# Last product tile fed by SBUF-to-SBUF row copies, with a shorter replicate ring and shared MLP buffers

A Trainium2 kernel in raw Bass, reviewed for correctness before it was run.

## The reference

~~~python
import numpy as np
import jax
import jax.numpy as jnp
def _softmax(x, axis=-1):
    return jax.nn.softmax(x, axis=axis)
def _gelu(x):
    return jax.nn.gelu(x, approximate=True)
def _silu(x):
    return jax.nn.silu(x)
def _sigmoid(x):
    return jax.nn.sigmoid(x)
def _layernorm(x, axis=-1, eps=1e-05):
    m = jnp.mean(x, axis=axis, keepdims=True)
    v = jnp.var(x, axis=axis, keepdims=True)
    return (x - m) / jnp.sqrt(v + eps)
def _scatter_add(tgt, idx, src, axis=0):
    return tgt.at[idx].add(src)
def _segment_sum(src, seg, n):
    return jax.ops.segment_sum(src, seg, n)
kernel_name = 'mk_dlrm_tower_d1_rec_r8_f91a1b'
def setup_inputs(seed: int=0):
    np.random.seed(seed)
    _w = jnp.asarray
    def _rec_inputs():
        import jax
        import jax.numpy as jnp
        _tk = jax.random.key(seed)
        dense_ctx = jax.random.normal(jax.random.fold_in(_tk, 190), (2048, 16), jnp.float32)
        ids = jnp.stack([jax.random.randint(jax.random.fold_in(_tk, 200 + f), (2048,), 0, v, jnp.int32) for f, v in enumerate([1000, 1000, 125000, 12500, 12500, 1000, 125000, 12500, 125000, 12500, 1000, 1250, 125000, 125000, 1000, 12500, 125000, 1000, 1250, 1250, 125000, 125000, 12500, 12500, 1000, 1000, 125000, 1250, 125000, 125000, 12500, 12500, 1000, 125000, 1000, 125000, 12500, 1000, 12500])], axis=1)
        tbl_0 = 0.05 * jax.random.normal(jax.random.fold_in(_tk, 500 + 0), (1000, 16), jnp.float32)
        tbl_1 = 0.05 * jax.random.normal(jax.random.fold_in(_tk, 500 + 1), (1000, 16), jnp.float32)
        tbl_2 = 0.05 * jax.random.normal(jax.random.fold_in(_tk, 500 + 2), (125000, 16), jnp.float32)
        tbl_3 = 0.05 * jax.random.normal(jax.random.fold_in(_tk, 500 + 3), (12500, 16), jnp.float32)
        tbl_4 = 0.05 * jax.random.normal(jax.random.fold_in(_tk, 500 + 4), (12500, 16), jnp.float32)
        tbl_5 = 0.05 * jax.random.normal(jax.random.fold_in(_tk, 500 + 5), (1000, 16), jnp.float32)
        tbl_6 = 0.05 * jax.random.normal(jax.random.fold_in(_tk, 500 + 6), (125000, 16), jnp.float32)
        tbl_7 = 0.05 * jax.random.normal(jax.random.fold_in(_tk, 500 + 7), (12500, 16), jnp.float32)
        tbl_8 = 0.05 * jax.random.normal(jax.random.fold_in(_tk, 500 + 8), (125000, 16), jnp.float32)
        tbl_9 = 0.05 * jax.random.normal(jax.random.fold_in(_tk, 500 + 9), (12500, 16), jnp.float32)
        tbl_10 = 0.05 * jax.random.normal(jax.random.fold_in(_tk, 500 + 10), (1000, 16), jnp.float32)
        tbl_11 = 0.05 * jax.random.normal(jax.random.fold_in(_tk, 500 + 11), (1250, 16), jnp.float32)
        tbl_12 = 0.05 * jax.random.normal(jax.random.fold_in(_tk, 500 + 12), (125000, 16), jnp.float32)
        tbl_13 = 0.05 * jax.random.normal(jax.random.fold_in(_tk, 500 + 13), (125000, 16), jnp.float32)
        tbl_14 = 0.05 * jax.random.normal(jax.random.fold_in(_tk, 500 + 14), (1000, 16), jnp.float32)
        tbl_15 = 0.05 * jax.random.normal(jax.random.fold_in(_tk, 500 + 15), (12500, 16), jnp.float32)
        tbl_16 = 0.05 * jax.random.normal(jax.random.fold_in(_tk, 500 + 16), (125000, 16), jnp.float32)
        tbl_17 = 0.05 * jax.random.normal(jax.random.fold_in(_tk, 500 + 17), (1000, 16), jnp.float32)
        tbl_18 = 0.05 * jax.random.normal(jax.random.fold_in(_tk, 500 + 18), (1250, 16), jnp.float32)
        tbl_19 = 0.05 * jax.random.normal(jax.random.fold_in(_tk, 500 + 19), (1250, 16), jnp.float32)
        tbl_20 = 0.05 * jax.random.normal(jax.random.fold_in(_tk, 500 + 20), (125000, 16), jnp.float32)
        tbl_21 = 0.05 * jax.random.normal(jax.random.fold_in(_tk, 500 + 21), (125000, 16), jnp.float32)
        tbl_22 = 0.05 * jax.random.normal(jax.random.fold_in(_tk, 500 + 22), (12500, 16), jnp.float32)
        tbl_23 = 0.05 * jax.random.normal(jax.random.fold_in(_tk, 500 + 23), (12500, 16), jnp.float32)
        tbl_24 = 0.05 * jax.random.normal(jax.random.fold_in(_tk, 500 + 24), (1000, 16), jnp.float32)
        tbl_25 = 0.05 * jax.random.normal(jax.random.fold_in(_tk, 500 + 25), (1000, 16), jnp.float32)
        tbl_26 = 0.05 * jax.random.normal(jax.random.fold_in(_tk, 500 + 26), (125000, 16), jnp.float32)
        tbl_27 = 0.05 * jax.random.normal(jax.random.fold_in(_tk, 500 + 27), (1250, 16), jnp.float32)
        tbl_28 = 0.05 * jax.random.normal(jax.random.fold_in(_tk, 500 + 28), (125000, 16), jnp.float32)
        tbl_29 = 0.05 * jax.random.normal(jax.random.fold_in(_tk, 500 + 29), (125000, 16), jnp.float32)
        tbl_30 = 0.05 * jax.random.normal(jax.random.fold_in(_tk, 500 + 30), (12500, 16), jnp.float32)
        tbl_31 = 0.05 * jax.random.normal(jax.random.fold_in(_tk, 500 + 31), (12500, 16), jnp.float32)
        tbl_32 = 0.05 * jax.random.normal(jax.random.fold_in(_tk, 500 + 32), (1000, 16), jnp.float32)
        tbl_33 = 0.05 * jax.random.normal(jax.random.fold_in(_tk, 500 + 33), (125000, 16), jnp.float32)
        tbl_34 = 0.05 * jax.random.normal(jax.random.fold_in(_tk, 500 + 34), (1000, 16), jnp.float32)
        tbl_35 = 0.05 * jax.random.normal(jax.random.fold_in(_tk, 500 + 35), (125000, 16), jnp.float32)
        tbl_36 = 0.05 * jax.random.normal(jax.random.fold_in(_tk, 500 + 36), (12500, 16), jnp.float32)
        tbl_37 = 0.05 * jax.random.normal(jax.random.fold_in(_tk, 500 + 37), (1000, 16), jnp.float32)
        tbl_38 = 0.05 * jax.random.normal(jax.random.fold_in(_tk, 500 + 38), (12500, 16), jnp.float32)
        _rk = jax.random.fold_in(_tk, 7)
        W_top1 = 0.0606339 * jax.random.normal(jax.random.fold_in(_tk, 801), (272, 512), jnp.float32)
        W_top2 = 0.0441942 * jax.random.normal(jax.random.fold_in(_tk, 802), (512, 256), jnp.float32)
        W_top3 = 0.0625 * jax.random.normal(jax.random.fold_in(_tk, 803), (256, 1), jnp.float32)
        b_top1 = jnp.zeros((512,), jnp.float32)
        b_top2 = jnp.zeros((256,), jnp.float32)
        return (dense_ctx, ids, tbl_0, tbl_1, tbl_2, tbl_3, tbl_4, tbl_5, tbl_6, tbl_7, tbl_8, tbl_9, tbl_10, tbl_11, tbl_12, tbl_13, tbl_14, tbl_15, tbl_16, tbl_17, tbl_18, tbl_19, tbl_20, tbl_21, tbl_22, tbl_23, tbl_24, tbl_25, tbl_26, tbl_27, tbl_28, tbl_29, tbl_30, tbl_31, tbl_32, tbl_33, tbl_34, tbl_35, tbl_36, tbl_37, tbl_38, W_top1, b_top1, W_top2, b_top2, W_top3)
    dense_ctx, ids, tbl_0, tbl_1, tbl_2, tbl_3, tbl_4, tbl_5, tbl_6, tbl_7, tbl_8, tbl_9, tbl_10, tbl_11, tbl_12, tbl_13, tbl_14, tbl_15, tbl_16, tbl_17, tbl_18, tbl_19, tbl_20, tbl_21, tbl_22, tbl_23, tbl_24, tbl_25, tbl_26, tbl_27, tbl_28, tbl_29, tbl_30, tbl_31, tbl_32, tbl_33, tbl_34, tbl_35, tbl_36, tbl_37, tbl_38, W_top1, b_top1, W_top2, b_top2, W_top3 = _rec_inputs()
    def _L0_rec_setup():
        import jax, jax.numpy as jnp
        import numpy as np
        NUM_FIELD = 39
        CIN_SIZE = [128, 128]
        EMBED_DIM = 16
        BATCH = 256
        key = jax.random.key(seed)
        k1, k2, k3 = jax.random.split(key, 3)
        x_emb = jax.random.normal(k1, (BATCH, NUM_FIELD, EMBED_DIM), dtype=jnp.float32)
        W0 = jax.random.normal(k2, (CIN_SIZE[0], NUM_FIELD * NUM_FIELD), dtype=jnp.float32) * 0.02
        W1 = jax.random.normal(k3, (CIN_SIZE[1], CIN_SIZE[0] * NUM_FIELD), dtype=jnp.float32) * 0.02
        return {'x_emb': x_emb, 'W0': W0, 'W1': W1}
    _L0_rec_all = _L0_rec_setup()
    _L0_rec_in = {k: v for k, v in _L0_rec_all.items() if k in ('W0', 'W1')}
    del _L0_rec_all
    return {'dense_ctx': dense_ctx, 'ids': ids, 'tbl_0': tbl_0, 'tbl_1': tbl_1, 'tbl_2': tbl_2, 'tbl_3': tbl_3, 'tbl_4': tbl_4, 'tbl_5': tbl_5, 'tbl_6': tbl_6, 'tbl_7': tbl_7, 'tbl_8': tbl_8, 'tbl_9': tbl_9, 'tbl_10': tbl_10, 'tbl_11': tbl_11, 'tbl_12': tbl_12, 'tbl_13': tbl_13, 'tbl_14': tbl_14, 'tbl_15': tbl_15, 'tbl_16': tbl_16, 'tbl_17': tbl_17, 'tbl_18': tbl_18, 'tbl_19': tbl_19, 'tbl_20': tbl_20, 'tbl_21': tbl_21, 'tbl_22': tbl_22, 'tbl_23': tbl_23, 'tbl_24': tbl_24, 'tbl_25': tbl_25, 'tbl_26': tbl_26, 'tbl_27': tbl_27, 'tbl_28': tbl_28, 'tbl_29': tbl_29, 'tbl_30': tbl_30, 'tbl_31': tbl_31, 'tbl_32': tbl_32, 'tbl_33': tbl_33, 'tbl_34': tbl_34, 'tbl_35': tbl_35, 'tbl_36': tbl_36, 'tbl_37': tbl_37, 'tbl_38': tbl_38, 'W_top1': W_top1, 'b_top1': b_top1, 'W_top2': W_top2, 'b_top2': b_top2, 'W_top3': W_top3, 'L0_rec_W0': _L0_rec_in['W0'], 'L0_rec_W1': _L0_rec_in['W1']}
def reference(dense_ctx, ids, tbl_0, tbl_1, tbl_2, tbl_3, tbl_4, tbl_5, tbl_6, tbl_7, tbl_8, tbl_9, tbl_10, tbl_11, tbl_12, tbl_13, tbl_14, tbl_15, tbl_16, tbl_17, tbl_18, tbl_19, tbl_20, tbl_21, tbl_22, tbl_23, tbl_24, tbl_25, tbl_26, tbl_27, tbl_28, tbl_29, tbl_30, tbl_31, tbl_32, tbl_33, tbl_34, tbl_35, tbl_36, tbl_37, tbl_38, W_top1, b_top1, W_top2, b_top2, W_top3, L0_rec_W0, L0_rec_W1):
    import jax
    import jax.numpy as jnp
    def _L0_rec_ref(x_emb, W0, W1):
        import jax, jax.numpy as jnp
        import numpy as np
        NUM_FIELD = 39
        CIN_SIZE = [128, 128]
        EMBED_DIM = 16
        BATCH = 256
        B, F, D = x_emb.shape
        x = x_emb
        outs = []
        for W in (W0, W1):
            last = x.shape[1]
            inter = (x[:, :, None, :] * x_emb[:, None, :, :]).reshape(B, last * F, D)
            x = jnp.einsum('bid,hi->bhd', inter, W)
            outs.append(x.sum(axis=-1))
        return jnp.concatenate(outs, axis=-1)
    e = jnp.stack([tbl_0[ids[:, 0]], tbl_1[ids[:, 1]], tbl_2[ids[:, 2]], tbl_3[ids[:, 3]], tbl_4[ids[:, 4]], tbl_5[ids[:, 5]], tbl_6[ids[:, 6]], tbl_7[ids[:, 7]], tbl_8[ids[:, 8]], tbl_9[ids[:, 9]], tbl_10[ids[:, 10]], tbl_11[ids[:, 11]], tbl_12[ids[:, 12]], tbl_13[ids[:, 13]], tbl_14[ids[:, 14]], tbl_15[ids[:, 15]], tbl_16[ids[:, 16]], tbl_17[ids[:, 17]], tbl_18[ids[:, 18]], tbl_19[ids[:, 19]], tbl_20[ids[:, 20]], tbl_21[ids[:, 21]], tbl_22[ids[:, 22]], tbl_23[ids[:, 23]], tbl_24[ids[:, 24]], tbl_25[ids[:, 25]], tbl_26[ids[:, 26]], tbl_27[ids[:, 27]], tbl_28[ids[:, 28]], tbl_29[ids[:, 29]], tbl_30[ids[:, 30]], tbl_31[ids[:, 31]], tbl_32[ids[:, 32]], tbl_33[ids[:, 33]], tbl_34[ids[:, 34]], tbl_35[ids[:, 35]], tbl_36[ids[:, 36]], tbl_37[ids[:, 37]], tbl_38[ids[:, 38]]], axis=1)
    z = _L0_rec_ref(e, L0_rec_W0, L0_rec_W1)
    z = z.reshape(z.shape[0], -1)
    h = jnp.concatenate([z, dense_ctx], axis=1)
    h = jnp.maximum(h @ W_top1 + b_top1, 0.0)
    h = jnp.maximum(h @ W_top2 + b_top2, 0.0)
    y = h @ W_top3
    return y
_drawn_inputs = setup_inputs
def setup_inputs(seed=0):
    import zlib
    import numpy as np
    out = dict(_drawn_inputs(seed))
    spreads = {'b_top1': (0.0, 0.1), 'b_top2': (0.0, 0.1)}
    factors = {'tbl_0': 8.0,
     'tbl_1': 8.0,
     'tbl_2': 8.0,
     'tbl_3': 8.0,
     'tbl_4': 8.0,
     'tbl_5': 8.0,
     'tbl_6': 8.0,
     'tbl_7': 8.0,
     'tbl_8': 8.0,
     'tbl_9': 8.0,
     'tbl_10': 8.0,
     'tbl_11': 8.0,
     'tbl_12': 8.0,
     'tbl_13': 8.0,
     'tbl_14': 8.0,
     'tbl_15': 8.0,
     'tbl_16': 8.0,
     'tbl_17': 8.0,
     'tbl_18': 8.0,
     'tbl_19': 8.0,
     'tbl_20': 8.0,
     'tbl_21': 8.0,
     'tbl_22': 8.0,
     'tbl_23': 8.0,
     'tbl_24': 8.0,
     'tbl_25': 8.0,
     'tbl_26': 8.0,
     'tbl_27': 8.0,
     'tbl_28': 8.0,
     'tbl_29': 8.0,
     'tbl_30': 8.0,
     'tbl_31': 8.0,
     'tbl_32': 8.0,
     'tbl_33': 8.0,
     'tbl_34': 8.0,
     'tbl_35': 8.0,
     'tbl_36': 8.0,
     'tbl_37': 8.0,
     'tbl_38': 8.0,
     'L0_rec_W1': 8.0}
    for name, (base, spread) in spreads.items():
        noise = np.random.default_rng([zlib.crc32(name.encode()), seed]).standard_normal(out[name].shape)
        drawn = base * np.exp(spread * noise) if base else spread * noise
        out[name] = jnp.asarray(drawn.astype(out[name].dtype))
    for name, factor in factors.items():
        out[name] = (out[name] * factor).astype(out[name].dtype)
    return out
~~~

## The kernel before

This version passed the check below.

~~~python
import numpy as np
import concourse.bass as bass
from concourse import mybir
from contextlib import ExitStack
F = 39
D = 16
B = 2048
H = 128
SHIFTS = (F + 1) // 2
PER_TILE = 3
KT = -(-SHIFTS // PER_TILE)
ROWS = PER_TILE * F
TB = 128
TILES = B // TB
CB = 32
COLS = CB * D
CPT = TB // CB
TPI = 2
CPI = CPT * TPI
NB = TB * TPI
ITERS = B // NB
Q = COLS // 128
QB = CB // Q
FO = F + 1
ET = 4
DPB = D // ET
H1, H2 = 512, 256
M1, M2 = H1 // 128, H2 // 128
ET_STEPS = ((2, 3), (2, 4), (2, 5), (2, 6))
MLP1_STEPS = ((6, 0), (6, 1), (6, 2), (6, 4), (6, 5), (6, 6))
MLP2_STEPS = ((7, 1), (7, 2), (7, 3), (7, 4))
MLP3_STEP = (7, 6)
LO_RING = 2
RING = 4
REPS = KT + 1
REP_BANKS = 3
LAYER1 = ((0, 2, 1, 1, 1, 1, 1),) + 3 * ((2, 1, 1, 1, 1, 1, 1),) + ((2, 2, 1, 1, 1, 1, 0),)
def after(engine, semaphore, value):
    if isinstance(value, int) and value <= 0:
        return
    engine.wait_ge(semaphore, value)
def rows_of(k):
    return min(PER_TILE, SHIFTS - k * PER_TILE) * F
def fields_at(c, k):
    if not 1 <= c <= len(LAYER1):
        return range(0)
    first = sum(map(sum, LAYER1[:c - 1])) + sum(LAYER1[c - 1][:k])
    return range(first, first + LAYER1[c - 1][k])
def rep_bank(c, item):
    n = c * REPS + item
    return n % REP_BANKS if n + 1 < CPI * REPS else (n - 2) % REP_BANKS
def rep_before(c, item):
    bank, back = rep_bank(c, item), 0
    while True:
        item -= 1
        if item < 0:
            item, c, back = KT, (c - 1) % CPI, back + 1
        if rep_bank(c, item) == bank:
            return back, item
def chunk_after(it, c):
    return (it, c + 1) if c + 1 < CPI else (it + 1, 0)
def chunk_before(it, c):
    return (it, c - 1) if c else (it - 1, CPI - 1)
def cin_tower(nc, dense_t, ids, tables, w_top1, b_top1, w_top2, b_top2, w_top3, w0, w1,
              select, identity, e_scratch, out):
    f32, f32r, i32 = mybir.dt.float32, mybir.dt.float32r, mybir.dt.int32
    ALU = mybir.AluOpType
    ACT = mybir.ActivationFunctionType
    ctx = ExitStack()
    with ctx:
        def sb(name, shape, dt=f32):
            return ctx.enter_context(nc.sbuf_tensor(name, shape, dt))
        def ps(name, shape, dt=f32):
            return ctx.enter_context(nc.psum_tensor(name, shape, dt))
        def sem(name):
            return ctx.enter_context(nc.semaphore(name))
        SELECTED = ROWS + SHIFTS * F
        select_r = sb("select_r", [2 * FO, SELECTED], f32r)
        ident = sb("ident", [128, 128])
        w0_hi = sb("w0_hi", [ROWS, KT, H], f32r)
        w0_lo = sb("w0_lo", [ROWS, KT, H], f32r)
        w1T = sb("w1T", [H, F, H])
        wt1_cin = sb("wt1_cin", [128, 2, H1])
        wt1_dense = sb("wt1_dense", [D, H1])
        wt2 = sb("wt2", [128, M1, H2])
        wt3 = sb("wt3", [128, M2])
        bias1 = sb("bias1", [128, M1])
        bias2 = sb("bias2", [128, M2])
        ids_sb = [sb(f"ids_sb{n}", [128, F], i32) for n in range(2)]
        e_rows = [sb(f"e_rows{n}", [128, F * D]) for n in range(2)]
        e_parts = sb("e_parts", [128, D, 2, FO])
        eT = [sb(f"eT{n}", [2 * FO, TB, D], f32r) for n in range(2)]
        e3 = [sb(f"e3_{n}", [ROWS, COLS]) for n in range(2)]
        products = sb("products", [ROWS, RING, COLS])
        product_hi = sb("product_hi", [ROWS, RING, COLS], f32r)
        product_lo = sb("product_lo", [ROWS, LO_RING, COLS], f32r)
        x1 = sb("x1", [H, COLS])
        x1T_hi = sb("x1T_hi", [128, Q, H], f32r)
        x1T_lo = sb("x1T_lo", [128, Q, H], f32r)
        e_diag = [sb(f"e_diag{n}", [128, QB, Q, 2, FO], f32r) for n in range(2)]
        G = sb("G", [H, FO, 2 * NB])
        staging = G[:, :, :].rearrange("p f b -> p (f b)")
        w0_both = staging[0:ROWS, 0:2 * KT * H].rearrange("p (a k h) -> p a k h", a=2, k=KT)
        w0_sum = w0_both[:, 0, :, :]
        select_f = staging[0:2 * FO, 2 * KT * H:2 * KT * H + SELECTED]
        z2 = sb("z2", [H, NB])
        dense_now = sb("dense_now", [D, NB])
        h1 = sb("h1", [128, M1, NB])
        h2 = sb("h2", [128, M2, NB])
        y = sb("y", [1, NB])
        rep_ps = [ps(f"rep_ps{n}", [128, COLS]) for n in range(REP_BANKS)]
        x1_ps = ps("x1_ps", [H, COLS])
        aux_ps = ps("aux_ps", [128, 512])
        g_ps = [ps(f"g_ps{n}", [128, QB * FO]) for n in range(2)]
        mlp_ps = ps("mlp_ps", [128, 2, NB])
        consts_loaded = sem("consts_loaded")
        w0_loaded = sem("w0_loaded")
        w1_loaded = sem("w1_loaded")
        dense_loaded = sem("dense_loaded")
        mlp_loaded = sem("mlp_loaded")
        select_ready = sem("select_ready")
        w0_step = sem("w0_step")
        w0_split = sem("w0_split")
        ids_loaded = [sem(f"ids_loaded{n}") for n in range(2)]
        gathered = [sem(f"gathered{n}") for n in range(2)]
        tiles_begun = sem("tiles_begun")
        e_hi_ready = sem("e_hi_ready")
        split_done = sem("split_done")
        eT_in_ps = sem("eT_in_ps")
        eT_ready = sem("eT_ready")
        e3_in_ps = sem("e3_in_ps")
        e3_ready = sem("e3_ready")
        rep_in_ps = sem("rep_in_ps")
        product_ready = sem("product_ready")
        hi_ready = sem("hi_ready")
        lo_ready = sem("lo_ready")
        contracted = sem("contracted")
        x1_ready = sem("x1_ready")
        e_stored = sem("e_stored")
        e_diag_ready = [sem(f"e_diag_ready{n}") for n in range(2)]
        x1T_in_ps = sem("x1T_in_ps")
        x1T_hi_ready = sem("x1T_hi_ready")
        x1T_lo_ready = sem("x1T_lo_ready")
        g_in_ps = sem("g_in_ps")
        e_diag_free = sem("e_diag_free")
        g_ready = sem("g_ready")
        z2_in_ps = sem("z2_in_ps")
        z2_ready = sem("z2_ready")
        h1_in_ps = sem("h1_in_ps")
        h1_ready = sem("h1_ready")
        h2_in_ps = sem("h2_in_ps")
        h2_ready = sem("h2_ready")
        y_in_ps = sem("y_in_ps")
        y_ready = sem("y_ready")
        y_stored = sem("y_stored")
        block = ctx.enter_context(nc.Block())
        @block.sync
        def _(sp):
            for slot in range(TPI):
                sp.dma_start(ids_sb[slot][:, :], ids[slot * TB:(slot + 1) * TB, :]).then_inc(ids_loaded[slot], 16)
            sp.dma_start(ident[:, :], identity).then_inc(consts_loaded, 16)
            sp.dma_start(select_f, select).then_inc(consts_loaded, 16)
            sp.dma_start(w0_both, w0).then_inc(w0_loaded, 16)
            sp.dma_start(w1T[:, :, :], w1).then_inc(w1_loaded, 16)
            sp.dma_start(wt1_cin[:, :, :], w_top1[0:2 * H, :].rearrange("(k p) n -> p k n", p=128)).then_inc(mlp_loaded, 16)
            sp.dma_start(wt1_dense[:, :], w_top1[2 * H:2 * H + D, :]).then_inc(mlp_loaded, 16)
            sp.dma_start(wt2[:, :, :], w_top2.rearrange("(k p) n -> p k n", p=128)).then_inc(mlp_loaded, 16)
            sp.dma_start(wt3[:, :], w_top3).then_inc(mlp_loaded, 16)
            sp.dma_start(bias1[:, :], b_top1).then_inc(mlp_loaded, 16)
            sp.dma_start(bias2[:, :], b_top2).then_inc(mlp_loaded, 16)
            def store_parts(t, first_row):
                sp.wait_ge(split_done, t + 1)
                sp.dma_start(e_scratch[bass.ds(first_row, TB), :, :], e_parts[:, :, :, :].rearrange("b d q f -> b d (q f)")).then_inc(e_stored, 16)
            def spread(it, c):
                g = it * CPI + c
                if isinstance(it, int) and g == 0:
                    sp.wait_ge(e_stored, 16)
                sp.wait_ge(e_diag_free, g + 1)
                rows = e_scratch[bass.ds(it * NB + c * CB, CB), :, :].rearrange("(q b) d x -> b d q x", b=QB)
                for b in range(QB):
                    sp.dma_start(e_diag[c % 2][b * D:(b + 1) * D, b, :, :, :].rearrange("p q a f -> p q (a f)").bitcast(f32),
                                 rows[b]).then_inc(e_diag_ready[c % 2], 16)
            def load_dense(it):
                after(sp, h1_in_ps, 2 * it)
                sp.dma_start(dense_now[:, :], dense_t[:, bass.ds(it * NB, NB)]).then_inc(dense_loaded, 16)
            def store_y(it):
                sp.wait_ge(y_ready, it + 1)
                sp.dma_start(out.rearrange("b o -> o b")[:, bass.ds(it * NB, NB)], y[:, :]).then_inc(y_stored, 16)
            def body(it, first=False, final=False):
                for c in range(CPI):
                    spread(it, c)
                    if c % CPT == 1 and not (final and c >= CPT):
                        store_parts(it * TPI + c // CPT + 1, it * NB + (c // CPT + 1) * TB)
                    if c == 2 and not first:
                        load_dense(it - 1)
                    if c % CPT == 0 and not final:
                        slot = c // CPT
                        sp.wait_ge(gathered[slot], (it + 1) * (16 * F))
                        sp.dma_start(ids_sb[slot][:, :], ids[bass.ds((it + 1) * NB + slot * TB, TB), :]).then_inc(ids_loaded[slot], 16)
                if not first:
                    store_y(it - 1)
            store_parts(0, 0)
            body(0, first=True)
            with sp.Fori(1, ITERS - 1) as it:
                body(it)
            body(ITERS - 1, final=True)
            load_dense(ITERS - 1)
            store_y(ITERS - 1)
            sp.wait_ge(y_stored, 16 * ITERS)
        @block.gpsimd
        def _(pool):
            def body(it):
                for slot in range(TPI):
                    pool.wait_ge(ids_loaded[slot], it * 16 + 16)
                    after(pool, split_done, (it - 1) * TPI + slot + 1)
                    pool.sem_inc(tiles_begun, 1)
                    for f in range(F):
                        nc.gpsimd.indirect_dma_start(
                            out=e_rows[slot][:, f * D:(f + 1) * D], out_offset=None, in_=tables[f],
                            in_offset=bass.IndirectOffsetOnAxis(ap=ids_sb[slot][:, f:f + 1], axis=0),
                        ).then_inc(gathered[slot], 16)
            body(0)
            with pool.Fori(1, ITERS) as it:
                body(it)
        @block.tensor
        def _(pe):
            def columns(c):
                return eT[c // CPT][:, :, :].rearrange("r b d -> r (b d)")[:, c % CPT * COLS:(c % CPT + 1) * COLS]
            def transpose_e(t, n):
                pe.wait_ge(split_done, t + 1)
                after(pe, eT_ready, t * ET + n)
                for m in range(DPB):
                    last = nc.tensor.transpose(aux_ps[0:2 * FO, m * TB:(m + 1) * TB],
                                               e_parts[:, n * DPB + m, :, :].rearrange("b q f -> b (q f)"), ident[:, :])
                last.then_inc(eT_in_ps, 1)
            def replicate(it, c, item):
                g = it * CPI + c
                if item == 0 and c % CPT == 0:
                    pe.wait_ge(eT_ready, (it * TPI + c // CPT + 1) * ET)
                back, before = rep_before(c, item)
                if before == 0:
                    after(pe, e3_ready, g - back + 1)
                else:
                    after(pe, product_ready, (g - back) * KT + before)
                bank = rep_ps[rep_bank(c, item)]
                if item == 0:
                    nc.tensor.matmul(bank[0:ROWS, :], select_r[:, 0:ROWS], columns(c), start=True, stop=True).then_inc(e3_in_ps, 1)
                else:
                    rows, at = rows_of(item - 1), item * ROWS
                    nc.tensor.matmul(bank[0:rows, :], select_r[:, at:at + rows], columns(c), start=True, stop=True).then_inc(rep_in_ps, 1)
            def contract(it, c, k):
                g = it * CPI + c
                if k == 0:
                    after(pe, x1_ready, g)
                pe.wait_ge(hi_ready, g * KT + k + 1)
                rows, slot = rows_of(k), (c * KT + k) % RING
                nc.tensor.matmul(x1_ps[:, :], w0_hi[0:rows, k, :], product_hi[0:rows, slot, :], start=(k == 0), stop=False)
                nc.tensor.matmul(x1_ps[:, :], w0_lo[0:rows, k, :], product_hi[0:rows, slot, :], start=False, stop=False)
                pe.wait_ge(lo_ready, g * KT + k + 1)
                last = nc.tensor.matmul(x1_ps[:, :], w0_hi[0:rows, k, :], product_lo[0:rows, (c * KT + k) % LO_RING, :],
                                        start=False, stop=(k == KT - 1))
                last.then_inc(contracted, 1)
            def transpose_x1(it, c, final=False):
                g = it * CPI + c
                pe.wait_ge(x1_ready, g + 1)
                after(pe, x1T_lo_ready, g)
                if (c % CPT, 0) == (2, 0) and not final:
                    pe.wait_ge(eT_ready, (it * TPI + c // CPT + 2) * ET)
                for q in range(Q):
                    last = nc.tensor.transpose(aux_ps[:, q * 128:(q + 1) * 128], x1[:, q * 128:(q + 1) * 128], ident[:, :])
                last.then_inc(x1T_in_ps, 1)
            def make_g(it, c, q, final=False):
                g = it * CPI + c
                if q == 0:
                    pe.wait_ge(x1T_hi_ready, g + 1)
                    pe.wait_ge(x1T_lo_ready, g + 1)
                    pe.wait_ge(e_diag_ready[c % 2], (it * (CPI // 2) + c // 2 + 1) * (16 * QB))
                after(pe, g_ready, Q * g + q - 1)
                if q == Q - 1 and c % CPT == 2 and not final:
                    pe.wait_ge(e_stored, (it * TPI + c // CPT + 2) * 16)
                for n, (x, part) in enumerate(((x1T_hi, 0), (x1T_hi, 1), (x1T_lo, 0))):
                    last = nc.tensor.matmul(g_ps[q % 2][:, :], x[:, q, :], e_diag[c % 2][:, :, q, part, :],
                                            start=(n == 0), stop=(n == 2))
                last.then_inc(e_diag_free if q == Q - 1 else g_in_ps, 1)
            def layer1(it, fields):
                for j in fields:
                    if j == 0:
                        pe.wait_ge(g_ready, Q * CPI * (it + 1))
                        after(pe, y_ready, it)
                    last = nc.tensor.matmul(mlp_ps[:, 0, :], w1T[:, j, :], G[:, j, bass.ds(it % 2 * NB, NB)],
                                            start=(j == 0), stop=(j == F - 1))
                    if j == F - 1:
                        last.then_inc(z2_in_ps, 1)
            def mlp1(it, third):
                if third == 0:
                    pe.wait_ge(z2_ready, it + 1)
                    pe.wait_ge(dense_loaded, 16 * (it + 1))
                if third == 3:
                    pe.wait_ge(h1_ready, it * M1 + 2)
                operands = ((wt1_cin[:, 0, :], G[:, F, bass.ds(it % 2 * NB, NB)]), (wt1_dense[:, :], dense_now[:, :]),
                            (wt1_cin[:, 1, :], z2[:, :]))
                for n in (2 * third, 2 * third + 1):
                    m, part = n // 3, n % 3
                    weights, x = operands[part]
                    last = nc.tensor.matmul(mlp_ps[:, m % 2, :], weights[:, m * 128:(m + 1) * 128], x,
                                            start=(part == 0), stop=(part == 2))
                if third % 3 == 2:
                    last.then_inc(h1_in_ps, 1)
            def mlp2(it, quarter):
                if quarter == 0:
                    pe.wait_ge(h1_ready, (it + 1) * M1)
                for n in (2 * quarter, 2 * quarter + 1):
                    m, k = n // M1, n % M1
                    last = nc.tensor.matmul(mlp_ps[:, m, :], wt2[:, k, m * 128:(m + 1) * 128], h1[:, k, :],
                                            start=(k == 0), stop=(k == M1 - 1))
                if quarter == 3:
                    last.then_inc(h2_in_ps, 1)
            def mlp3(it):
                pe.wait_ge(h2_ready, (it + 1) * M2)
                for k in range(M2):
                    last = nc.tensor.matmul(mlp_ps[0:1, 0, :], wt3[:, k:k + 1], h2[:, k, :], start=(k == 0), stop=(k == M2 - 1))
                last.then_inc(y_in_ps, 1)
            def chunk(it, c, first=False, final=False):
                has_last = not (first and c == 0)
                has_next = not (final and c == CPI - 1)
                next_tile = it * TPI + c // CPT + 1
                makes_eT = not (final and c >= CPT)
                last = chunk_before(it, c)
                for k in range(KT):
                    for item in ((k + 5, k + 6) if k == KT - 1 else (k + 5,)):
                        if item < REPS:
                            replicate(it, c, item)
                        elif has_next:
                            replicate(*chunk_after(it, c), item - REPS)
                    if makes_eT and (c % CPT, k) in ET_STEPS:
                        if (c % CPT, k) == ET_STEPS[0]:
                            after(pe, x1T_lo_ready, it * CPI + c)
                        transpose_e(next_tile, ET_STEPS.index((c % CPT, k)))
                    if has_last:
                        if k == 1:
                            transpose_x1(*last, final and c >= CPT)
                        if k >= KT - Q:
                            make_g(*last, k - (KT - Q), final and c >= CPT)
                    if not first:
                        layer1(it - 1, fields_at(c, k))
                        if (c, k) in MLP1_STEPS:
                            mlp1(it - 1, MLP1_STEPS.index((c, k)))
                        if (c, k) in MLP2_STEPS:
                            mlp2(it - 1, MLP2_STEPS.index((c, k)))
                        if (c, k) == MLP3_STEP:
                            mlp3(it - 1)
                    contract(it, c, k)
            pe.wait_ge(consts_loaded, 32)
            for n in range(ET):
                transpose_e(0, n)
            pe.wait_ge(select_ready, 1)
            pe.wait_ge(w0_split, 2)
            for item in range(5):
                replicate(0, 0, item)
            for c in range(CPI):
                chunk(0, c, first=True)
            pe.wait_ge(w1_loaded, 16)
            pe.wait_ge(mlp_loaded, 6 * 16)
            with pe.Fori(1, ITERS - 1) as it:
                for c in range(CPI):
                    chunk(it, c)
            end = ITERS - 1
            for c in range(CPI):
                chunk(end, c, final=True)
            transpose_x1(end, CPI - 1)
            for q in range(Q):
                make_g(end, CPI - 1, q)
            layer1(end, range(F))
            for n in range(len(MLP1_STEPS)):
                mlp1(end, n)
            for n in range(len(MLP2_STEPS)):
                mlp2(end, n)
            mlp3(end)
        @block.scalar
        def _(act):
            def copy_eT(slot, t, n):
                act.wait_ge(eT_in_ps, t * ET + n + 1)
                nc.scalar.copy(eT[slot][:, :, n * DPB:(n + 1) * DPB].rearrange("r b d -> r d b"),
                               aux_ps[0:2 * FO, :].rearrange("r (d b) -> r d b", b=TB)).then_inc(eT_ready, 1)
            def copy_e3(it, c):
                act.wait_ge(e3_in_ps, it * CPI + c + 1)
                nc.scalar.copy(e3[c % 2][:, :], rep_ps[rep_bank(c, 0)][0:ROWS, :]).then_inc(e3_ready, 1)
            def round_product(it, c, k):
                g = it * CPI + c
                act.wait_ge(product_ready, g * KT + k + 1)
                after(act, contracted, g * KT + k + 1 - RING)
                n, rows = c * KT + k, rows_of(k)
                nc.scalar.copy(product_hi[0:rows, n % RING, :], products[0:rows, n % RING, :]).then_inc(hi_ready, 1)
            def copy_x1(it, c):
                act.wait_ge(contracted, (it * CPI + c + 1) * KT)
                nc.scalar.copy(x1[:, :], x1_ps[:, :]).then_inc(x1_ready, 1)
            def round_x1T(it, c):
                act.wait_ge(x1T_in_ps, it * CPI + c + 1)
                nc.scalar.copy(x1T_hi[:, :, :].rearrange("p q i -> p (q i)"), aux_ps[:, :]).then_inc(x1T_hi_ready, 1)
            def copy_g(it, c, q):
                if q == Q - 1:
                    act.wait_ge(e_diag_free, it * CPI + c + 3)
                else:
                    act.wait_ge(g_in_ps, (it * CPI + c) * (Q - 1) + q + 1)
                nc.scalar.copy(G[:, :, bass.ds(it % 2 * NB + c * CB + q * QB, QB)].rearrange("i f b -> i b f"),
                               g_ps[q % 2][:, :].rearrange("i (b f) -> i b f", f=FO)).then_inc(g_ready, 1)
            def copy_z2(it):
                act.wait_ge(z2_in_ps, it + 1)
                nc.scalar.copy(z2[:, :], mlp_ps[:, 0, :]).then_inc(z2_ready, 1)
            def relu1(it, pair):
                act.wait_ge(h1_in_ps, it * 2 + pair + 1)
                for m in (2 * pair, 2 * pair + 1):
                    nc.scalar.activation(h1[:, m, :], mlp_ps[:, m % 2, :], ACT.Relu, bias=bias1[:, m:m + 1]).then_inc(h1_ready, 1)
            def relu2(it):
                act.wait_ge(h2_in_ps, it + 1)
                for m in range(M2):
                    nc.scalar.activation(h2[:, m, :], mlp_ps[:, m, :], ACT.Relu, bias=bias2[:, m:m + 1]).then_inc(h2_ready, 1)
            def copy_y(it):
                act.wait_ge(y_in_ps, it + 1)
                after(act, y_stored, 16 * it)
                nc.scalar.copy(y[:, :], mlp_ps[0:1, 0, :]).then_inc(y_ready, 1)
            def chunk(it, c, first=False, final=False):
                has_last = not (first and c == 0)
                has_next = not (final and c == CPI - 1)
                next_tile = it * TPI + c // CPT + 1
                makes_eT = not (final and c >= CPT)
                last = chunk_before(it, c)
                for k in range(KT):
                    if k + 1 < KT:
                        round_product(it, c, k + 1)
                    elif has_next:
                        round_product(*chunk_after(it, c), 0)
                    if k == 0 and has_last:
                        copy_x1(*last)
                    if k == KT - 4 and has_next:
                        copy_e3(*chunk_after(it, c))
                    c1, k1 = (c, k - 1) if k else (c - 1, KT - 1)
                    if makes_eT and (c % CPT, k) in ET_STEPS:
                        copy_eT((c // CPT + 1) % TPI, next_tile, ET_STEPS.index((c % CPT, k)))
                    if k > KT - Q and has_last:
                        copy_g(*last, k1 - (KT - Q))
                    if k == 0 and not (first and c <= 1):
                        copy_g(*chunk_before(*last), Q - 1)
                    if not first and c1 >= 0:
                        if len(fields_at(c1, k1)) and fields_at(c1, k1)[-1] == F - 1:
                            copy_z2(it - 1)
                        if (c1, k1) in MLP1_STEPS[2::3]:
                            relu1(it - 1, MLP1_STEPS[2::3].index((c1, k1)))
                        if (c1, k1) == MLP2_STEPS[-1]:
                            relu2(it - 1)
                    if k == 1 and has_last:
                        round_x1T(*last)
                    if (c, k) == MLP3_STEP and not first:
                        copy_y(it - 1)
            for n in range(ET):
                copy_eT(0, 0, n)
            act.wait_ge(mlp_loaded, 6 * 16)
            copy_e3(0, 0)
            round_product(0, 0, 0)
            for c in range(CPI):
                chunk(0, c, first=True)
            with act.Fori(1, ITERS - 1) as it:
                for c in range(CPI):
                    chunk(it, c)
            end = ITERS - 1
            for c in range(CPI):
                chunk(end, c, final=True)
            copy_x1(end, CPI - 1)
            copy_g(end, CPI - 2, Q - 1)
            round_x1T(end, CPI - 1)
            for q in range(Q):
                copy_g(end, CPI - 1, q)
            copy_z2(end)
            for pair in range(M1 // 2):
                relu1(end, pair)
            relu2(end)
            copy_y(end)
        @block.vector
        def _(dve):
            dve.wait_ge(consts_loaded, 32)
            nc.vector.tensor_copy(select_r[:, :], select_f).then_inc(select_ready, 1)
            for n in range(2):
                nc.vector.memset(e_diag[n][:, :, :, :, :].bitcast(f32), 0.0).then_inc(e_diag_free, 1)
            nc.vector.memset(e_parts[:, :, 0, F], 1.0)
            nc.vector.memset(e_parts[:, :, 1, F], 0.0)
            dve.wait_ge(w0_loaded, 16)
            nc.vector.memset(w0_both[0:F, 1, 0, :], 0.0).then_inc(w0_step, 1)
            dve.wait_ge(w0_step, 1)
            nc.vector.tensor_tensor(w0_sum, w0_sum, w0_both[:, 1, :, :], ALU.add).then_inc(w0_step, 1)
            dve.wait_ge(w0_step, 2)
            nc.vector.tensor_copy(w0_hi[:, :, :], w0_sum).then_inc(w0_split, 1)
            dve.wait_ge(w0_split, 1)
            nc.vector.tensor_tensor(w0_lo[:, :, :], w0_sum, w0_hi[:, :, :].bitcast(f32), ALU.subtract).then_inc(w0_split, 1)
            def split_hi(t, it, slot):
                dve.wait_ge(gathered[slot], (it + 1) * (16 * F))
                after(dve, eT_in_ps, ET * t)
                after(dve, e_stored, 16 * t)
                nc.vector.tensor_copy(e_parts[:, :, 0, 0:F].bitcast(f32r),
                                      e_rows[slot][:, :].rearrange("b (f d) -> b d f", d=D)).then_inc(e_hi_ready, 1)
            def split_lo(t, slot):
                dve.wait_ge(e_hi_ready, t + 1)
                nc.vector.tensor_tensor(e_parts[:, :, 1, 0:F], e_rows[slot][:, :].rearrange("b (f d) -> b d f", d=D),
                                        e_parts[:, :, 0, 0:F], ALU.subtract).then_inc(split_done, 1)
            def multiply(it, c, k):
                g = it * CPI + c
                n, rows = c * KT + k, rows_of(k)
                if k == 0:
                    dve.wait_ge(e3_ready, g + 1)
                dve.wait_ge(rep_in_ps, g * KT + k + 1)
                nc.vector.tensor_tensor(products[0:rows, n % RING, :], rep_ps[rep_bank(c, k + 1)][0:rows, :],
                                        e3[c % 2][0:rows, :], ALU.mult).then_inc(product_ready, 1)
            def lower_part(it, c, k):
                g = it * CPI + c
                n, rows = c * KT + k, rows_of(k)
                dve.wait_ge(hi_ready, g * KT + k + 1)
                after(dve, contracted, g * KT + k + 1 - LO_RING)
                nc.vector.tensor_tensor(product_lo[0:rows, n % LO_RING, :], products[0:rows, n % RING, :],
                                        product_hi[0:rows, n % RING, :].bitcast(f32), ALU.subtract).then_inc(lo_ready, 1)
            def lower_x1T(it, c):
                dve.wait_ge(x1T_hi_ready, it * CPI + c + 1)
                nc.vector.tensor_tensor(x1T_lo[:, :, :].rearrange("p q i -> p (q i)"), aux_ps[:, :],
                                        x1T_hi[:, :, :].rearrange("p q i -> p (q i)").bitcast(f32),
                                        ALU.subtract).then_inc(x1T_lo_ready, 1)
            def chunk(it, c, first=False, final=False):
                has_last = not (first and c == 0)
                has_next = not (final and c == CPI - 1)
                last = chunk_before(it, c)
                for k in range(KT):
                    if k + 1 < KT:
                        multiply(it, c, k + 1)
                    elif has_next:
                        multiply(*chunk_after(it, c), 0)
                    lower_part(it, c, k)
                    if k == 2 and has_last:
                        lower_x1T(*last)
                    if c == 1 and k == 4:
                        split_hi(it * TPI + 1, it, 1)
                    if c == 1 and k == 6:
                        split_lo(it * TPI + 1, 1)
                    if c == CPT + 1 and k == 4 and not final:
                        split_hi(it * TPI + 2, it + 1, 0)
                    if c == CPT + 1 and k == 6 and not final:
                        split_lo(it * TPI + 2, 0)
            split_hi(0, 0, 0)
            split_lo(0, 0)
            multiply(0, 0, 0)
            for c in range(CPI):
                chunk(0, c, first=True)
            with dve.Fori(1, ITERS - 1) as it:
                for c in range(CPI):
                    chunk(it, c)
            end = ITERS - 1
            for c in range(CPI):
                chunk(end, c, final=True)
            lower_x1T(end, CPI - 1)
_INS = ["dense_ctx", "ids"] + [f"tbl_{f}" for f in range(F)] + [
    "W_top1", "b_top1", "W_top2", "b_top2", "W_top3", "L0_rec_W0", "L0_rec_W1"]
def _constants():
    copies = np.zeros((2, FO, ROWS + SHIFTS * F), np.float32)
    for j in range(F):
        for s in range(PER_TILE):
            copies[:, j, s * F + j] = 1.0
        for s in range(SHIFTS):
            copies[:, (j + s) % F, ROWS + s * F + j] = 1.0
    return {"select": copies.reshape(2 * FO, -1), "identity": np.eye(128, dtype=np.float32)}
def kernel(**inputs):
    import concourse.bacc as _bacc
    from concourse.bass_utils import run_bass_kernel_spmd as _run
    nc = _bacc.Bacc("TRN2", target_bir_lowering=False, num_devices=1)
    arrays, aps = {}, {}
    given = {name: np.ascontiguousarray(inputs[name]) for name in _INS}
    given.update(_constants())
    w0 = given["L0_rec_W0"].reshape(H, F, F)
    j = np.tile(np.arange(F), KT * PER_TILE)
    k = (j + np.repeat(np.arange(KT * PER_TILE), F)) % F
    both = np.stack([w0[:, j, k], w0[:, k, j]])
    given["L0_rec_W0"] = np.ascontiguousarray(both.reshape(2, H, KT, ROWS).transpose(3, 0, 2, 1))
    given["L0_rec_W1"] = np.ascontiguousarray(given["L0_rec_W1"].reshape(H, H, F).transpose(1, 2, 0))
    given["dense_ctx"] = np.ascontiguousarray(given["dense_ctx"].T)
    for name in ("b_top1", "b_top2", "W_top3"):
        given[name] = np.ascontiguousarray(given[name].reshape(-1, 128).T)
    for name, a in given.items():
        arrays[f"in_{name}_dram"] = a
        aps[name] = nc.dram_tensor(f"in_{name}_dram", a.shape, mybir.dt.from_np(a.dtype), kind="ExternalInput").ap()
    out = nc.dram_tensor("out_0_dram", (B, 1), mybir.dt.float32, kind="ExternalOutput").ap()
    e_scratch = nc.dram_tensor("e_scratch", (B, D, 2 * FO), mybir.dt.float32, kind="Internal").ap()
    cin_tower(nc, aps["dense_ctx"], aps["ids"], [aps[f"tbl_{f}"] for f in range(F)], aps["W_top1"], aps["b_top1"],
              aps["W_top2"], aps["b_top2"], aps["W_top3"], aps["L0_rec_W0"], aps["L0_rec_W1"],
              aps["select"], aps["identity"], e_scratch, out)
    r = _run(nc, [arrays], core_ids=[0])
    return r.results[0]["out_0_dram"]
~~~

## The change

The change drops one replicate matmul per chunk. Shifts 18 and 19 are contiguous row ranges of the tripled `e3` tile, so two DMAs copy those rows into a new double-buffered `shifted` tile, and the last product reads it in place of PSUM. The replicate ring shrinks to seven items per chunk with a fixed lookahead of five, and the bank rotation becomes a plain modulo. To make room in SBUF, `z2` and `y` become views of the second half of `h2`, whose live ranges follow one another in the MLP.

~~~diff
--- before.py
+++ after.py
@@ -31,10 +31,11 @@
 MLP2_STEPS = ((7, 1), (7, 2), (7, 3), (7, 4))
 MLP3_STEP = (7, 6)
 LO_RING = 2
 RING = 4
-REPS = KT + 1
+REPS = KT
 REP_BANKS = 3
+AHEAD = 5
 LAYER1 = ((0, 2, 1, 1, 1, 1, 1),) + 3 * ((2, 1, 1, 1, 1, 1, 1),) + ((2, 2, 1, 1, 1, 1, 0),)
 def after(engine, semaphore, value):
     if isinstance(value, int) and value <= 0:
         return
@@ -46,16 +47,15 @@
         return range(0)
     first = sum(map(sum, LAYER1[:c - 1])) + sum(LAYER1[c - 1][:k])
     return range(first, first + LAYER1[c - 1][k])
 def rep_bank(c, item):
-    n = c * REPS + item
-    return n % REP_BANKS if n + 1 < CPI * REPS else (n - 2) % REP_BANKS
+    return (c * REPS + item) % REP_BANKS
 def rep_before(c, item):
     bank, back = rep_bank(c, item), 0
     while True:
         item -= 1
         if item < 0:
-            item, c, back = KT, (c - 1) % CPI, back + 1
+            item, c, back = REPS - 1, (c - 1) % CPI, back + 1
         if rep_bank(c, item) == bank:
             return back, item
 def chunk_after(it, c):
     return (it, c + 1) if c + 1 < CPI else (it + 1, 0)
@@ -90,8 +90,9 @@
         e_rows = [sb(f"e_rows{n}", [128, F * D]) for n in range(2)]
         e_parts = sb("e_parts", [128, D, 2, FO])
         eT = [sb(f"eT{n}", [2 * FO, TB, D], f32r) for n in range(2)]
         e3 = [sb(f"e3_{n}", [ROWS, COLS]) for n in range(2)]
+        shifted = [sb(f"shifted{n}", [rows_of(KT - 1), COLS]) for n in range(2)]
         products = sb("products", [ROWS, RING, COLS])
         product_hi = sb("product_hi", [ROWS, RING, COLS], f32r)
         product_lo = sb("product_lo", [ROWS, LO_RING, COLS], f32r)
         x1 = sb("x1", [H, COLS])
@@ -102,13 +103,13 @@
         staging = G[:, :, :].rearrange("p f b -> p (f b)")
         w0_both = staging[0:ROWS, 0:2 * KT * H].rearrange("p (a k h) -> p a k h", a=2, k=KT)
         w0_sum = w0_both[:, 0, :, :]
         select_f = staging[0:2 * FO, 2 * KT * H:2 * KT * H + SELECTED]
-        z2 = sb("z2", [H, NB])
         dense_now = sb("dense_now", [D, NB])
         h1 = sb("h1", [128, M1, NB])
         h2 = sb("h2", [128, M2, NB])
-        y = sb("y", [1, NB])
+        z2 = h2[:, 1, :]
+        y = h2[0:1, 1, :]
         rep_ps = [ps(f"rep_ps{n}", [128, COLS]) for n in range(REP_BANKS)]
         x1_ps = ps("x1_ps", [H, COLS])
         aux_ps = ps("aux_ps", [128, 512])
         g_ps = [ps(f"g_ps{n}", [128, QB * FO]) for n in range(2)]
@@ -130,8 +131,9 @@
         eT_ready = sem("eT_ready")
         e3_in_ps = sem("e3_in_ps")
         e3_ready = sem("e3_ready")
         rep_in_ps = sem("rep_in_ps")
+        shifted_ready = [sem(f"shifted_ready{n}") for n in range(2)]
         product_ready = sem("product_ready")
         hi_ready = sem("hi_ready")
         lo_ready = sem("lo_ready")
         contracted = sem("contracted")
@@ -179,16 +181,22 @@
                 rows = e_scratch[bass.ds(it * NB + c * CB, CB), :, :].rearrange("(q b) d x -> b d q x", b=QB)
                 for b in range(QB):
                     sp.dma_start(e_diag[c % 2][b * D:(b + 1) * D, b, :, :, :].rearrange("p q a f -> p q (a f)").bitcast(f32),
                                  rows[b]).then_inc(e_diag_ready[c % 2], 16)
+            def shift_rows(it, c):
+                sp.wait_ge(e3_ready, it * CPI + c + 1)
+                for n in range(rows_of(KT - 1) // F):
+                    shift = (KT - 1) * PER_TILE + n
+                    sp.dma_start(shifted[c % 2][n * F:(n + 1) * F, :], e3[c % 2][shift:shift + F, :]).then_inc(shifted_ready[c % 2], 16)
             def load_dense(it):
                 after(sp, h1_in_ps, 2 * it)
                 sp.dma_start(dense_now[:, :], dense_t[:, bass.ds(it * NB, NB)]).then_inc(dense_loaded, 16)
             def store_y(it):
                 sp.wait_ge(y_ready, it + 1)
                 sp.dma_start(out.rearrange("b o -> o b")[:, bass.ds(it * NB, NB)], y[:, :]).then_inc(y_stored, 16)
             def body(it, first=False, final=False):
                 for c in range(CPI):
+                    shift_rows(it, c)
                     spread(it, c)
                     if c % CPT == 1 and not (final and c >= CPT):
                         store_parts(it * TPI + c // CPT + 1, it * NB + (c // CPT + 1) * TB)
                     if c == 2 and not first:
@@ -326,13 +334,12 @@
                 next_tile = it * TPI + c // CPT + 1
                 makes_eT = not (final and c >= CPT)
                 last = chunk_before(it, c)
                 for k in range(KT):
-                    for item in ((k + 5, k + 6) if k == KT - 1 else (k + 5,)):
-                        if item < REPS:
-                            replicate(it, c, item)
-                        elif has_next:
-                            replicate(*chunk_after(it, c), item - REPS)
+                    if k + AHEAD < REPS:
+                        replicate(it, c, k + AHEAD)
+                    elif has_next:
+                        replicate(*chunk_after(it, c), k + AHEAD - REPS)
                     if makes_eT and (c % CPT, k) in ET_STEPS:
                         if (c % CPT, k) == ET_STEPS[0]:
                             after(pe, x1T_lo_ready, it * CPI + c)
                         transpose_e(next_tile, ET_STEPS.index((c % CPT, k)))
@@ -354,9 +361,9 @@
             for n in range(ET):
                 transpose_e(0, n)
             pe.wait_ge(select_ready, 1)
             pe.wait_ge(w0_split, 2)
-            for item in range(5):
+            for item in range(AHEAD):
                 replicate(0, 0, item)
             for c in range(CPI):
                 chunk(0, c, first=True)
             pe.wait_ge(w1_loaded, 16)
@@ -431,9 +438,9 @@
                     elif has_next:
                         round_product(*chunk_after(it, c), 0)
                     if k == 0 and has_last:
                         copy_x1(*last)
-                    if k == KT - 4 and has_next:
+                    if k == REPS - AHEAD and has_next:
                         copy_e3(*chunk_after(it, c))
                     c1, k1 = (c, k - 1) if k else (c - 1, KT - 1)
                     if makes_eT and (c % CPT, k) in ET_STEPS:
                         copy_eT((c // CPT + 1) % TPI, next_tile, ET_STEPS.index((c % CPT, k)))
@@ -505,10 +512,15 @@
                 g = it * CPI + c
                 n, rows = c * KT + k, rows_of(k)
                 if k == 0:
                     dve.wait_ge(e3_ready, g + 1)
-                dve.wait_ge(rep_in_ps, g * KT + k + 1)
-                nc.vector.tensor_tensor(products[0:rows, n % RING, :], rep_ps[rep_bank(c, k + 1)][0:rows, :],
+                if k < KT - 1:
+                    dve.wait_ge(rep_in_ps, g * (KT - 1) + k + 1)
+                    x = rep_ps[rep_bank(c, k + 1)]
+                else:
+                    dve.wait_ge(shifted_ready[c % 2], (it * (CPI // 2) + c // 2 + 1) * (16 * rows // F))
+                    x = shifted[c % 2]
+                nc.vector.tensor_tensor(products[0:rows, n % RING, :], x[0:rows, :],
                                         e3[c % 2][0:rows, :], ALU.mult).then_inc(product_ready, 1)
             def lower_part(it, c, k):
                 g = it * CPI + c
                 n, rows = c * KT + k, rows_of(k)
~~~

## The check

The check is the build for the chip, then a run in the instruction-level simulator with its race detector on. The run must end, and the outputs must be finite and agree with the reference within bounds. The ways it can end:

A. it passes
B. a data race: two accesses to the same memory (SBUF, PSUM or DRAM) that nothing orders, a PSUM bank conflict among them
C. a semaphore race: a wait that different increments can meet, or an increment or clear that is not ordered with a wait and can change what the wait sees
D. deadlock or hang: instructions wait on each other for ever, whether the build finds the cycle, the simulator stops, or the run times out
E. NaN or inf turns up in an output or on the way
F. wrong values: finite, but they differ from the reference by more than the check allows
G. a read of memory that was never written or still holds another tile's data, or an access out of bounds
H. the build refuses the kernel: no space, an operand or instruction that the hardware rules do not allow, or a check of the builder such as low-precision accumulation
I. the chip stops the program with an error

## The review, before the run

**Row copies.** `e3` row r holds field r mod 39 on 117 rows. The source slices `e3[shift:shift+F]` with shift 18 and 19 therefore give fields (j+18)%39 and (j+19)%39, as `_constants` did, and stay in range. `shifted` has 78 rows, which equals `rows_of(6)`. Both multiply inputs are fp32 and start at partition 0. The values are the same hi+lo sums as before.

**`shifted_ready`.** Two DMAs per chunk add 32, and the wait step is `16 * rows // F` = 1248//39 = 32. Each parity gets four chunks per trip, matching `it * (CPI // 2) + c // 2 + 1`. The DMA for chunk c+2 waits on `e3_ready` g+3. That `copy_e3` runs after `round_product(c+1, 3)` has seen `product_ready` (g+1)*7+4, hence after `multiply(c, 6)` and its wait. So `shifted` and `e3` are free when rewritten, and no two generations share the semaphore.

**Replicate banks.** There are 56 items per trip and 56 % 3 = 2, so the wrap shortens the reuse distance of banks 0 and 1 to two. `rep_before(0,0)` gives (1,5), `(0,1)` gives (1,6) and `(0,2)` gives (1,4), which are the true last users. Item 0 of the next trip is issued at k=2 of chunk 7 and needs product 4. DVE makes that at its k=3, after `lower_part(7,2)`, which needs only `contract(7,0)`. Item 1 at k=3 needs product 5, which needs `contract(7,1)`. Neither is a cycle. `rep_in_ps` rises by 6 per chunk and the wait uses `g * (KT - 1) + k + 1`. `copy_e3` moves to k=2, where PE issues item 0.

**SP order.** `shift_rows(it,c)` precedes `store_parts`, whose `split_done` comes at DVE k=6 of chunk 1 or 5. `multiply(c,6)` at k=5 is therefore already served. `store_y(it-1)` at the end of a body waits for `copy_y` in chunk 7, which needs nothing from the next body. No deadlock found.

**SBUF space.** The sum is about 212,700 bytes per partition. The Trainium skill's SBUF page gives 224 KiB less 16 KiB of descriptor scratch, which is about 208 KiB. It fits by under 300 bytes, so padding is a small risk.

**`z2`, `h2[:,1,:]` and `y` on one buffer.** Within one trip the order holds:
- `copy_z2` goes through `z2_ready` to `mlp1`.
- `mlp2` goes through `h2_in_ps` to `relu2`.
- `mlp3` goes through `y_in_ps` to `copy_y`, then `y_ready` to the store DMA.

Across trips it does not hold. `store_y(it-1)` reads `h2[0:1, 1, :]` by DMA. The next writer of those bytes is now `copy_z2(it)`, whose only wait is `act.wait_ge(z2_in_ps, it + 1)`.

Behind that, PE's `layer1` waits `after(pe, y_ready, it)`. That proves ACT wrote `y`, not that the DMA finished reading it. The wait for the DMA, `after(act, y_stored, 16 * it)`, sits in `copy_y(it)`, which follows both `copy_z2(it)` and `relu2(it)` on ACT. It was enough while `y` had its own tensor and `copy_y` was its only writer.

With numbers: `store_y(0)` is issued at the end of body 1 and raises `y_stored` to 16. `copy_z2(1)` in chunk 5 of trip 2 overwrites partition 0, and ACT first asks for `y_stored` 16 in chunk 7 of that trip. SP waits on `y_stored` only at the very end.

Later SP DMAs do not close the gap. The Trainium skill's DMA page says HWDGE completion is not FIFO per issuing engine, and it names the completion semaphore as the ordering a kernel author has. The time gap is long, many microseconds against a DMA of a few, so values would very likely be right. A detector that works from ordering should still report the DMA read against the ACT write.

This aliasing deserves the least trust. The fix is `after(act, y_stored, 16 * it)` in `copy_z2`.

Chances: A 0.18, B 0.66, C 0.02, D 0.03, E 0.01, F 0.02, G 0.01, H 0.06, I 0.01.
Forecast: B

## The result

The version failed with a data race.

~~~text
RaceCondition: Single-core race (core 0)
WRITE(h2) without proper synchronization with prior op READ(h2) that updates y_stored to 112, but this WRITE only waited on y_stored >= 96. The prior op is SDMA packets on HWDGE queue of SP (qSPDynamicHW) engines 0 (#695 on engine 0).
Prior Instruction I-713 :  SP DMACopy wait:S[y_ready]>=7 out=[dt.float32@out_0_dram_set+1536:[[256, 1], [1, 256]]] in=[dt.float32@h2_set+256:[[512, 1], [1, 256]]] queue=qSPDynamicHW mode=Copy oob_is_err=True cce_op=AluOpType.bypass single_packet=False ant_dge_precooked=True  update:S[y_stored]+=16
Current Instruction I-5376 : ACT TensorCopy wait:S[z2_in_ps]>=8 out=[dt.float32@h2_set+256:[[512, 128], [1, 256]]] in=[dt.float32@mlp_ps_set:[[512, 128], [1, 256]]]  update:S[z2_ready]++1
~~~

## The repair

A later version passed the same check. Against the failing version:

~~~diff
--- before.py
+++ after.py
@@ -412,6 +412,7 @@
                 nc.scalar.copy(G[:, :, bass.ds(it % 2 * NB + c * CB + q * QB, QB)].rearrange("i f b -> i b f"),
                                g_ps[q % 2][:, :].rearrange("i (b f) -> i b f", f=FO)).then_inc(g_ready, 1)
             def copy_z2(it):
+                after(act, y_stored, 16 * it)
                 act.wait_ge(z2_in_ps, it + 1)
                 nc.scalar.copy(z2[:, :], mlp_ps[:, 0, :]).then_inc(z2_ready, 1)
             def relu1(it, pair):
@@ -424,7 +425,6 @@
                     nc.scalar.activation(h2[:, m, :], mlp_ps[:, m, :], ACT.Relu, bias=bias2[:, m:m + 1]).then_inc(h2_ready, 1)
             def copy_y(it):
                 act.wait_ge(y_in_ps, it + 1)
-                after(act, y_stored, 16 * it)
                 nc.scalar.copy(y[:, :], mlp_ps[0:1, 0, :]).then_inc(y_ready, 1)
             def chunk(it, c, first=False, final=False):
                 has_last = not (first and c == 0)
~~~

## Which parts matter

Each of these was run through the same check:

- only the part of the repair at lines 415 to 415 (from `act.wait_ge(z2_in_ps, it + 1)`) of the failing version: passed the check
- only the part of the repair at lines 427 to 427 (from `after(act, y_stored, 16 * it)`) of the failing version: failed with a data race, as before

## Why

**The fault.** The change made `z2 = h2[:, 1, :]` and `y = h2[0:1, 1, :]`, so partition 0 of that half now has three tenants per trip: `z2`, then `h2`, then `y`. The last tenant is read by a DMA, `sp.dma_start(out.rearrange("b o -> o b")[:, bass.ds(it * NB, NB)], y[:, :]).then_inc(y_stored, 16)`. The first new write after that read is `copy_z2` of the next trip. Its only wait was `act.wait_ge(z2_in_ps, it + 1)`.

The wait for the DMA, `after(act, y_stored, 16 * it)`, stayed in `copy_y`. That was the right place while `y` was its own tensor and `copy_y` its only writer. After the aliasing, it comes behind two other writers on ACT, `copy_z2` and `relu2`.

**The message, counted out.** `ITERS` is 2048 / 256 = 8.
- The prior DMA waits for `y_ready>=7` and writes from output element 1536 = 6 * 256. It is `store_y(6)`, issued at the end of `body(ITERS - 1, final=True)`, and it raises `y_stored` to 112 = 16 * 7.
- The reported write waits for `z2_in_ps` >= 8. It is `copy_z2(7)`, the call `copy_z2(end)` in ACT's tail.
- ACT's latest wait on `y_stored` before it is in `copy_y(6)`, at 16 * 6 = 96. The wait for 112 is in `copy_y(7)`, which comes after `copy_z2(7)`.

The path through PE does not help. `layer1(7)` waits for `y_ready` 7, but the DMA starts on that same value. It proves that ACT wrote `y`, not that the DMA has read it. SP waits on `y_stored` only at its very end, so no engine hands the completion on to ACT.

**The repair.** The added line in `copy_z2`, `after(act, y_stored, 16 * it)`, is the cure. `copy_z2(7)` now waits for 112, the completion of the DMA that reads the bytes. ACT runs in program order, so `relu2(7)` and `copy_y(7)`, the later writers, are covered too. This is real ordering on the completion semaphore, not a way around the checker.

It adds no cycle. `store_y(it - 1)` needs `copy_y(it - 1)`, which precedes `copy_z2(it)` on ACT. `load_dense(ITERS - 1)` comes after `store_y(6)` on SP.

Removing the wait from `copy_y` is tidying: the same threshold has already been met in `copy_z2(it)`. The runs agree. The added line alone passed, and the removal alone failed with a data race as before.

**Not settled.** The loop's pairs, for example `store_y(0)` against `copy_z2(1)`, lack the same wait on `y_stored`, yet the message names the tail. In the loop, DMAs that SP issues after the store, such as those of `spread`, are waited for in full before `copy_z2`. The Trainium skill's DMA page says that an engine's completion increment lands only after every earlier write from that SDMA engine, so these DMAs may supply the order there. After `store_y(6)` SP issues only `load_dense(ITERS - 1)` and `store_y(ITERS - 1)`, and neither is waited for before `copy_z2(7)`. The tail also has the shortest gap. From `copy_y(6)` in the final chunk 7 to `copy_z2(7)` there is only the remaining work of that chunk and the tail, with its 39 `layer1` matmuls. In the loop, several chunks lie between. Whether that order, the gap or the detector's way of handling loops chose the pair, the output does not say. Giving `y` its own SBUF tensor again would also remove this pair of accesses, if space allowed (not run).

## On a chip

It could do harm: nothing in the failing code stops `copy_z2(end)` from writing partition 0 while the store DMA still reads it, and the output would then hold `z2` values in place of `y`. The store's full increment on `y_stored` would show that it has finished, and ACT does not wait for it before that write. Whether the window is ever hit was not measured, and the intervening work makes it likely that values would usually come out right.

## The review in hindsight

The forecast was right. The step that decided it was asking what `layer1`'s wait on `y_ready` proves: "That proves ACT wrote `y`, not that the DMA finished reading it." Finding that `after(act, y_stored, 16 * it)` sat behind both `copy_z2` and `relu2` on ACT completed the argument. The proposed fix is the line that passed alone.

One flaw is real. The review counted only a pair inside the loop, `store_y(0)` against `copy_z2(1)`, and concluded "The time gap is long, many microseconds". It did not look at the tail, where `copy_y(6)` is in the final chunk and `copy_z2(end)` follows after no further chunk. That is the pair the tool reported, and the place where the margin is smallest. It is also where "Later SP DMAs do not close the gap" is sure to hold: in the loop, later SP DMAs are waited for in full before `copy_z2`, and they may order the pair. The peeled calls after ACT's loop, from `copy_x1(end, CPI - 1)` to `copy_z2(end)`, would have shown it.

## What to carry to other kernels

When separate buffers are folded into one, list all tenants of the shared bytes in order around the loop, and check the edge from the last reader of one trip to the first writer of the next. If nothing else orders the last reader before it, the first writer of the merged buffer needs the wait that guarded the old one. A semaphore that says a DMA's source is ready does not say that the DMA has read it: where nothing else orders the write after that read, the writer needs the DMA's completion semaphore at that trip's own count, by its own wait or through another engine's. Check the peeled first and last trips as well as the loop, since their gaps can be the shortest.
